# A change to a kernel

A Trainium2 kernel in raw Bass. Each change is traced through the code before it is run; then its result is given, and at the end why.

## The inputs

The reference program's inputs, by name, type and shape:

~~~text
L0_attn_x: float32 [4, 1024, 256]
L0_attn_Wq: float32 [256, 256]
L0_attn_bq: float32 [256]
L0_attn_Wk: float32 [256, 256]
L0_attn_bk: float32 [256]
L0_attn_Wv: float32 [256, 256]
L0_attn_bv: float32 [256]
L0_attn_Wo: float32 [256, 256]
L0_attn_bo: float32 [256]
L0_ffn_w_gate: float32 [8, 256]
L0_ffn_W1: float32 [8, 256, 1024]
L0_ffn_b1: float32 [8, 1024]
L0_ffn_W2: float32 [8, 1024, 256]
L0_ffn_b2: float32 [8, 256]
L1_attn_h_filter: float32 [4, 256]
L1_attn_g_filter: float32 [4, 256]
L1_attn_h_synth: float32 [4, 256]
L1_attn_g_synth: float32 [4, 256]
L1_attn_norm_gamma: float32 [256]
L1_attn_norm_beta: float32 [256]
L1_ffn_gate_w: float32 [8, 256]
L1_ffn_w1: float32 [8, 256, 256]
L1_ffn_b1: float32 [8, 256]
L1_ffn_w2: float32 [8, 256, 256]
L1_ffn_b2: float32 [8, 256]
~~~

## The kernel

This version passes the check below. Parts that the changes do not touch are left out, as marked.

~~~python
from contextlib import ExitStack
import concourse.bass as bass
from concourse import mybir
FP32 = mybir.dt.float32
BF16 = mybir.dt.bfloat16
I32 = mybir.dt.int32
ALU = mybir.AluOpType
ACT = mybir.ActivationFunctionType
AX = mybir.AxisListType
P = 128
B, S, D = 4, 1024, 256
N = B * S
H, HD = 16, 16
KC = D // P
NT = N // P
TB = S // P
E = 8
NH = B * H
L1, L2 = S // 2, S // 4
HALF = 512
# ... lines 21 to 23 left out
RING = 3
MAXROWS = 2
SLOTS = 4
class Mem:
    uses = {}
    def __init__(self, nc, stack):
        self.nc, self.stack, self.sems = nc, stack, []
    def clear(self):
        for sem in self.sems:
            self.nc.gpsimd.sem_clear(sem)
    @staticmethod
    def label(name):
        n = Mem.uses[name] = Mem.uses.get(name, -1) + 1
        return f"{name}_{n}" if n else name
    def sb(self, name, shape, dt=FP32):
        return self.stack.enter_context(self.nc.sbuf_tensor(self.label(name), shape, dt))
    def ps(self, name, shape=(P, HALF), dt=FP32):
        return self.stack.enter_context(self.nc.psum_tensor(self.label(name), list(shape), dt))
    def sem(self, name):
        self.sems.append(self.stack.enter_context(self.nc.semaphore(self.label(name))))
        return self.sems[-1]
def wait_from(eng, sem, value):
    if not isinstance(value, int) or value > 0:
        eng.wait_ge(sem, value)
def wait_apart(eng, spare, sem, value):
    if not isinstance(value, int) or value > 0:
        eng.wait_ge(sem, value)
        eng.sem_inc(spare, 1)
# ... lines 52 to 64 left out
    c.ident = mem.sb("ident", [P, P])
# ... lines 66 to 83 left out
def stage_project(nc, a, c):
    CH = HALF
    with ExitStack() as stack:
        mem = Mem(nc, stack)
        w = mem.sb("w_qkv", [P, KC, 3 * D])
        bias = mem.sb("b_qk", [P, 2, KC])
        bv = mem.sb("bv_all", [P, D])
        xt = [mem.sb(f"xt{u}", [P, KC, CH]) for u in range(2)]
# ... lines 92 to 102 left out
        spare_p = mem.sem("a_spare")
        stored = [mem.sem(f"a_stored{u}") for u in range(4)]
        with nc.Block() as block:
            @block.sync
            def _(sp):
                sp.dma_start(w[:, :, :], a.wqkv.rearrange("(c p) n -> p c n", p=P)).then_inc(loaded_w, 16)
                sp.dma_start(bias[:, :, :], a.bqk).then_inc(loaded_w, 16)
                sp.dma_start(bv[:, :], a.bv.partition_broadcast(P)).then_inc(loaded_w, 16)
# ... lines 111 to 141 left out
            def _(act):
                def evacuate(b):
                    for u in range(2):
# ... lines 145 to 149 left out
                        for m in range(4):
# ... lines 151 to 153 left out
                            nc.scalar.activation(full[m % 2][:, :], pq[m][:, :], ACT.Identity,
                                                 bias=bias[:, m // 2, m % 2:m % 2 + 1]).then_inc(full_ready, 1)
                            wait_from(act, stored[m], b * 32 + 16 * u)
                            nc.scalar.activation(part[m][:, 0, :], pq[m][:, :], ACT.Identity,
                                                 bias=bias[:, m // 2, m % 2:m % 2 + 1]).then_inc(part1_ready, 1)
                peeled(act, B, evacuate)
            @block.gpsimd
            def _(pool):
                def second(b):
                    for u in range(2):
                        for m in range(4):
                            wait_apart(pool, spare_p, rest_ready, b * 8 + 4 * u + m + 1)
                            nc.gpsimd.tensor_copy(part[m][:, 1, :], rest[m % 2][:, :]).then_inc(part2_ready, 1)
                peeled(pool, B, second)
            @block.vector
            def _(dve):
# ... lines 170 to 178 left out
                def split(b):
                    for u in range(2):
# ... lines 181 to 186 left out
                        for t in range(4):
                            dve.wait_ge(v_ready, b * 8 + 4 * u + t + 1)
                            nc.vector.tensor_tensor(
                                c.v[:, bass.ds(b * H, H), u * 4 + t, :],
                                pv[t][:, 0:D].rearrange("p (h r) -> p h r", h=H),
                                bv[:, :].rearrange("p (h r) -> p h r", h=H), ALU.add).then_inc(v_done, 1)
# ... lines 193 to 199 stand in the diff
        qs = mem.sb("q_stack", [STACK + MAXROWS, SLOTS, S], BF16)
        ks = mem.sb("k_stack", [STACK + MAXROWS, SLOTS, S], BF16)
# ... lines 202 to 215 left out
        spare_p = mem.sem("b_spare")
# ... lines 217 to 219 left out
        best_done = mem.sem("b_best_done")
        neg_order, parts_done = mem.sem("b_neg_order"), mem.sem("b_parts")
# ... lines 222 to 228 stand in the diff
                if not (last and u >= 2):
                    yield kt, "max0"
                if kt == ROWS_AT and not (last and u == SLOTS - 1):
                    yield kt, "rows"
# ... lines 233 to 238 left out
        def first_units():
            for at in range(PROLOGUE):
# ... lines 241 to 247 stand in the diff
                return PROLOGUE + inside
            return g * PER_GROUP + (PROLOGUE - 1 + inside)
        def bank(g, first, last, u, j):
            base = PROLOGUE if first else PROLOGUE - 1
            return ring[(base + sum(len(list(units(first, last, w))) for w in range(u)) + j) % RING]
        def groups(eng, body):
            peeled_ends(eng, GROUPS, body)
        with nc.Block() as block:
            @block.sync
            def _(sp):
                def load(g, u):
                    for dst, src, deep in ((qs, c.q_parts, True), (ks, c.k_parts, False)):
                        at = 0
                        for n in (3, 2, 1):
                            if deep:
                                rows = src[bass.ds(g * SLOTS + u, 1), :, 0:n, :]
                                rows = rows.rearrange("h r s t -> (h r) s t")
                            else:
                                rows = src[bass.ds(g * SLOTS + u, 1), :, 3 - n:4 - n, :]
                                rows = rows.rearrange("h r s t -> (h r) s t").to_broadcast([HD, n, S])
                            sp.dma_start(dst[at:at + n * HD, u, :], rows).then_inc(slot_loaded[u], 16)
# ... lines 269 to 271 left out
                def rows(u, at):
# ... lines 273 to 275 left out
                def body(g, first, last):
                    for u in range(SLOTS):
                        if first and u == 0:
                            rows(0, FIRST_ROWS)
                        if not (last and u > 0):
                            wait_from(sp, scores_ready, (g * SLOTS + u) * KT)
                            load(g + (1 if u > 0 else 0), (u + 3) % SLOTS)
# ... lines 283 to 290 stand in the diff
                nc.gpsimd.memset(ks[STACK:STACK + MAXROWS, :, :], 1.0).then_inc(init, 1)
                for j, v in enumerate(vpad):
# ... lines 293 to 297 left out
                def negate(n, u):
                    wait_apart(pool, spare_p, parts_done, n)
                    wait_apart(pool, spare_p, best_done, n + 1)
                    nc.gpsimd.tensor_scalar(neg[:, :], best[u % 2][:, :], -1.0, None, ALU.mult).then_inc(neg_order, 1)
                    wait_apart(pool, spare_p, neg_order, n * 2 + 1)
                    nc.gpsimd.tensor_copy(negp[u % 2][:, 0, :], neg[:, :]).then_inc(neg_order, 1)
                    wait_apart(pool, spare_p, neg_order, n * 2 + 2)
# ... lines 305 to 308 left out
                def body(g, first, last):
                    for u in range(SLOTS):
                        n = g * SLOTS + u
                        wait_apart(pool, spare_p, pv_done, (n - 1) * 4)
# ... lines 313 to 318 left out
            def _(pe):
                def claim(at):
                    wait_from(pe, ring_used, at - RING + 1)
# ... lines 322 to 472 left out
        self.eng, self.sem, self.count = eng, sem, 0
# ... lines 474 to 477 left out
def bcast(ap, shape):
    return ap.to_broadcast(shape)
def stage_output(nc, a, c, w2, w2_loaded):
    PAIRS, HB = TB // 2, TB // 2
    with ExitStack() as stack:
        mem = Mem(nc, stack)
# ... lines 484 to 486 left out
        at = [mem.sb(f"c_attn{u}", [P, 2, D]) for u in range(2)]
        ot = [mem.sb(f"c_attn_t{u}", [P, 2, KC, P]) for u in range(2)]
        p_tr = [mem.ps(f"c_ps_t{u}") for u in range(2)]
        p_y = [mem.ps(f"c_ps_y{u}") for u in range(2)]
# ... lines 491 to 494 left out
        summed, spare, spare_p = mem.sem("c_summed"), mem.sem("c_spare"), mem.sem("c_spare_pool")
        ao = c.ao.rearrange("p (b h) t r -> p b h t r", b=B)
        FC = w2.shape[1] // E
# ... lines 498 to 513 left out
            def _(pool):
                def add_bias(b):
                    for h in range(2):
                        wait_apart(pool, spare_p, loaded_x[h], b * 16 + 16)
                        nc.gpsimd.tensor_tensor(xin[h][:, :, :], xin[h][:, :, :],
                                                bcast(bo[:, :].unsqueeze(1), [P, HB, D]), ALU.add)\
                            .then_inc(bias_added, 1)
                pool.wait_ge(loaded_b, 16)
                peeled(pool, B, add_bias)
# ... lines 523 to 583 left out
def stage_load_stats(nc, c, src):
    HB, HALVES = TB // 2, B * 2
    with ExitStack() as stack:
        mem = Mem(nc, stack)
        loaded = [mem.sem(f"l_loaded{h}") for h in range(HALVES)]
        rows = src.rearrange("(i p) d -> p i d", p=P)
        with nc.Block() as block:
            @block.sync
            def _(sp):
                for h in range(HALVES):
                    sp.dma_start(c.y[:, h * HB:(h + 1) * HB, :], rows[:, h * HB:(h + 1) * HB, :])\
                        .then_inc(loaded[h], 16)
            @block.vector
            def _(dve):
                for h in range(HALVES):
                    dve.wait_ge(loaded[h], 16)
                    for i in range(h * HB, (h + 1) * HB):
                        row_stats(nc, c, i)
# ... lines 602 to 604 left out
        mem = Mem(nc, stack)
# ... lines 606 to 631 left out
            def _(act):
                act.wait_ge(var_ready, 1)
                nc.scalar.activation(root[:, :], var[:, :], ACT.Sqrt).then_inc(root_ready, 1)
# ... lines 635 to 638 left out
def stage_gate(nc, c, wgate, rows):
    PAIRS, HB = TB // 2, TB // 2
    with ExitStack() as stack:
        mem = Mem(nc, stack)
        wg = mem.sb("g_w", [P, KC, E])
        st = [mem.sb(f"g_rows{u}", [P, HB, D]) for u in range(2)]
        xt = [mem.sb(f"g_rows_t{u}", [P, 2, KC, P]) for u in range(2)]
# ... lines 646 to 655 left out
        with nc.Block() as block:
            @block.sync
            def _(sp):
                sp.dma_start(wg[:, :, :], wgate.rearrange("(c p) e -> p c e", p=P)).then_inc(loaded_w, 16)
                def store(b):
                    for h in range(2):
                        sp.wait_ge(ready, b * PAIRS + 2 * h + 2)
                        sp.dma_start(halves[bass.ds(b, 1), h, :, :, :].rearrange("b p t d -> (b p) t d"),
                                     st[h][:, :, :]).then_inc(stored[h], 16)
                peeled(sp, B, store)
                for h in range(2):
                    sp.wait_ge(stored[h], 16 * B)
# ... lines 668 to 715 left out
            def _(act):
                def copy_logits(i, s):
                    act.wait_ge(gated, i + 1)
                    wait_from(act, logits_turned, i - 1)
                    nc.scalar.activation(lt[s % 2][:, :, :].rearrange("e j n -> e (j n)"), p_lt[s % 2][0:E, 0:2 * P],
                                         ACT.Copy).then_inc(lt_copied, 1)
                def copy(b, first, last):
                    for s in range(PAIRS):
                        act.wait_ge(turned, b * PAIRS + s + 1)
                        wait_from(act, gated, b * PAIRS + s - 1)
                        nc.scalar.activation(xt[s % 2][:, :, :, :].rearrange("p j c n -> p (j c n)"),
                                             p_tr[s % 2][:, :], ACT.Copy).then_inc(copied, 1)
                        if not (first and s == 0):
                            copy_logits(b * PAIRS + s - 1, (s - 1) % 2)
# ... lines 730 to 736 stand in the diff
        DEEP = 8
        names = ("ex", "pr", "pr2", "eq", "cand", "oh1", "oh2", "mask", "incl", "pos", "prod")
# ... lines 739 to 746 left out
        iota_t = mem.sb("e_iota_t", [P, tiles])
        token = mem.sb("e_token", [P, NT])
        small = {n: mem.sb(f"e_{n}", [P, NT]) for n in ("mx", "sm", "rc", "w1", "w2", "cm", "slot")}
        sloti = mem.sb("e_sloti", [P, NT], I32)
        hi_i = mem.sb("e_hi_i", [P, NT], I32)
        hi = mem.sb("e_hi", [P, 2, NT])
        value = mem.sb("e_value", [P, 2, NT, 2])
# ... lines 754 to 761 stand in the diff
        p_r, p_n, p_m = mem.ps("e_ps_rank"), mem.ps("e_ps_totals"), mem.ps("e_ps_map")
        made, shifted, ex_done = mem.sem("e_made"), mem.sem("e_shifted"), mem.sem("e_ex")
# ... lines 764 to 767 left out
        with nc.Block() as block:
            @block.sync
            def _(sp):
                for b in range(B):
                    sp.dma_start(sums[b * S:(b + 1) * S, :], rows[b * S:(b + 1) * S, :]).then_inc(sums_copied, 16)
                sp.wait_ge(sums_copied, 16 * B)
# ... lines 774 to 788 left out
            def _(act):
                act.wait_ge(shifted, 1)
                nc.scalar.activation(t["ex"][:, :, :], t["ex"][:, :, :], ACT.Exp).then_inc(ex_done, 1)
                if late_loads is not None:
                    late_loads(act)
            @block.vector
            def _(dve):
# ... lines 796 to 798 left out
                def wide(x):
# ... lines 800 to 810 left out
                v.tensor_tensor(t["ex"][:, :, :], lg, wide(small["mx"]), ALU.subtract).then_inc(shifted, 1)
# ... lines 812 to 816 left out
                link(v.tensor_reduce(small["w1"][:, :], t["pr"][:, :, :], axis=AX.X, op=ALU.max))
# ... lines 818 to 820 left out
                link(v.tensor_reduce(small["w2"][:, :], t["pr2"][:, :, :], axis=AX.X, op=ALU.max))
# ... lines 822 to 826 left out
                for e in range(E):
                    scan = v.tensor_tensor_scan(out=t["incl"][:, :, e], data0=unit[:, :], data1=totals[:, :, e],
                                                initial=0.0, op0=ALU.mult, op1=ALU.add)
                    link(scan)
                link(v.tensor_tensor(t["pos"][:, :, :].rearrange("p i e -> p (i e)"), p_r[:, 0:G],
                                     t["incl"][:, :, :].rearrange("p i e -> p (i e)"), ALU.add))
# ... lines 833 to 845 stand in the diff
                    link(v.scalar_tensor_tensor(out=cnt["drop"][:, :], in0=cnt["start"][:, :], scalar=float(P),
                                                in1=cnt["drop"][:, :], op0=ALU.mult, op1=ALU.add))
                link(v.tensor_tensor(t["pos"][:, :, :], t["pos"][:, :, :], per_expert(cnt["drop"]), ALU.add))
                for k, onehot in enumerate((t["oh1"], t["oh2"])):
                    link(v.tensor_tensor(t["prod"][:, :, :], t["pos"][:, :, :], onehot[:, :, :], ALU.mult))
                    link(v.tensor_reduce(small["slot"][:, :], t["prod"][:, :, :], axis=AX.X, op=ALU.add))
                    link(v.tensor_copy(sloti[:, :], small["slot"][:, :]))
                    link(v.tensor_scalar(hi_i[:, :], sloti[:, :], 7, None, ALU.arith_shift_right))
# ... lines 854 to 863 stand in the diff
                def outer_products(g, first, last):
                    for u in range(DEEP):
                        i, k = g * (DEEP // 2) + u // 2, u % 2
                        wait_from(dve, mapped, g * DEEP + u - (DEEP - 1))
                        v.tensor_scalar(oh_lo[u][:, :], iota_p[:, :], lo[:, k, bass.ds(i, 1)], None, ALU.is_equal)
                        v.scalar_tensor_tensor(
                            out=oh_hi[u][:, :, :], in0=bcast(iota_t[:, :].unsqueeze(1), [P, 2, tiles]),
                            scalar=hi[:, k, bass.ds(i, 1)],
                            in1=bcast(value[:, k, bass.ds(i, 1), :].rearrange("p i a -> p (i a)").unsqueeze(2),
                                      [P, 2, tiles]),
                            op0=ALU.is_equal, op1=ALU.mult).then_inc(hi_done, 1)
# ... lines 875 to 894 left out
def stage_experts(nc, c, tiles, fixed, F, w1, w2, b1, b2, func, rows, sums):
    FC = F // P
    HW = min(F, HALF)
    STEP, AHEAD = (2, 2) if fixed is None else (2 * fixed, fixed)
    with ExitStack() as stack:
        mem = Mem(nc, stack)
        ig = [mem.sb(f"m_ig{u}", [P, 1], I32) for u in range(AHEAD)]
        isc = [mem.sb(f"m_is{u}", [P, 1], I32) for u in range(2)]
        xg = [mem.sb(f"m_x{u}", [P, D]) for u in range(AHEAD)]
        xt = [mem.sb(f"m_xt{u}", [P, KC, P]) for u in range(2)]
        hs = [mem.sb(f"m_h{u}", [P, F]) for u in range(2)]
        ht = [mem.sb(f"m_ht{u}", [P, FC, P]) for u in range(2)]
        ys = [mem.sb(f"m_y{u}", [P, D]) for u in range(2)]
        p_x, p_y = mem.ps("m_ps_x"), mem.ps("m_ps_y")
# ... lines 909 to 911 left out
        idx_g, idx_s = mem.sem("m_idx_g"), mem.sem("m_idx_s")
        gathered = [mem.sem(f"m_gathered{u}") for u in range(AHEAD)]
        added = [mem.sem(f"m_added{u}") for u in range(2)]
        x_turned, x_copied = mem.sem("m_x_turned"), mem.sem("m_x_copied")
        h_made, biased, act_done = mem.sem("m_h_made"), mem.sem("m_biased"), mem.sem("m_act_done")
        h_turned, h_copied = mem.sem("m_h_turned"), mem.sem("m_h_copied")
        y_made, y_biased, y_scaled = mem.sem("m_y_made"), mem.sem("m_y_biased"), mem.sem("m_y_scaled")
        spare_p = mem.sem("m_spare")
        halves = F // HW
        with nc.Block() as block:
# ... lines 922 to 924 left out
            def _(pool):
                def gather(t, u):
                    wait_apart(pool, spare_p, idx_g, t + 1)
                    pool.indirect_dma_start(out=xg[u][:, :], out_offset=None, in_=rows,
                                            in_offset=bass.IndirectOffsetOnAxis(ap=ig[u][:, :], axis=0))\
                        .then_inc(gathered[u], 16)
                def add(t, u):
                    wait_apart(pool, spare_p, idx_s, t + 1)
                    wait_apart(pool, spare_p, y_scaled, t + 1)
                    pool.indirect_dma_start(out=sums, out_offset=bass.IndirectOffsetOnAxis(ap=isc[u][:, :], axis=0),
                                            in_=ys[u][:, :], in_offset=None, bounds_check=N - 1, oob_is_err=False,
                                            compute_op=ALU.add).then_inc(added[u], 16)
                for u in range(AHEAD):
                    gather(u, u)
                def body(g, first, last):
                    t = g * STEP
                    for u in range(STEP):
# ... lines 942 to 946 left out
                        if fixed is None:
                            wait_apart(pool, spare_p, added[u % 2], before[u % 2])
                        elif u - 1 in (0, fixed):
                            wait_apart(pool, spare_p, added[0], before[0])
                            wait_apart(pool, spare_p, added[1], before[1])
                        add(t + u - 1, (u - 1) % 2)
                steps(pool, body)
                if fixed is None:
                    pool.wait_ge(added[0], 8 * tiles)
                add(tiles - 1, 1)
                for u in range(2):
                    pool.wait_ge(added[u], 8 * tiles)
            @block.tensor
            def _(pe):
                def turn_x(g, u):
                    t, a = g * STEP + u, u % AHEAD
                    pe.wait_ge(gathered[a], g * (STEP // AHEAD * 16) + (u // AHEAD * 16 + 16))
                    wait_from(pe, x_copied, t)
                    for k in range(KC):
                        mm = nc.tensor.transpose(p_x[:, k * P:(k + 1) * P], xg[a][:, k * P:(k + 1) * P], c.ident[:, :])
                    mm.then_inc(x_turned, 1)
                owner = [pe.alloc_register(Mem.label("owner_pe")) for u in range(2)]
# ... lines 969 to 975 left out
                def first_product(t, u, e):
                    pe.wait_ge(x_copied, t + 1)
                    for half in range(halves):
                        wait_from(pe, biased, t * halves + (half - BUFS * halves + 1))
                        for k in range(KC):
                            mm = nc.tensor.matmul(p_hs[u % BUFS][:, half * HW:(half + 1) * HW], xt[u][:, k, :],
                                                  w1[:, bass.ds(e * KC + k, 1), half * HW:(half + 1) * HW]
                                                  .rearrange("p a f -> p (a f)"),
                                                  start=(k == 0), stop=(k == KC - 1))
                        mm.then_inc(h_made, 1)
# ... lines 986 to 993 left out
                def second_product(t, u, e):
                    wait_from(pe, y_biased, t)
                    for f in range(FC):
                        if f % (HW // P) == 0:
                            pe.wait_ge(h_copied, t * halves + f // (HW // P) + 1)
                        mm = nc.tensor.matmul(p_y[:, 0:D], ht[u][:, f, :],
                                              w2[:, bass.ds(e * FC + f, 1), :].rearrange("p a d -> p (a d)"),
                                              start=(f == 0), stop=(f == FC - 1))
                    mm.then_inc(y_made, 1)
# ... lines 1003 to 1018 left out
            def _(act):
                def scale_y(t, u):
                    act.wait_ge(y_biased, t + 1)
                    nc.scalar.activation(ys[u][:, :], ys[u][:, :], ACT.Copy, scale=c.gains[:, bass.ds(t, 1)])\
                        .then_inc(y_scaled, 1)
                def copy_x(t, u):
                    act.wait_ge(x_turned, t + 1)
                    wait_from(act, h_made, (t - 1) * halves)
                    nc.scalar.activation(xt[u][:, :, :].rearrange("p c n -> p (c n)"), p_x[:, 0:D], ACT.Identity)\
                        .then_inc(x_copied, 1)
                def body(g, first, last):
                    t = g * STEP
                    for u in range(STEP):
                        for half in range(halves):
                            act.wait_ge(biased, (t + u) * halves + half + 1)
                            span = hs[u % 2][:, half * HW:(half + 1) * HW]
                            nc.scalar.activation(span, span, func).then_inc(act_done, 1)
# ... lines 1036 to 1043 left out
            def _(dve):
                owner = [dve.alloc_register(Mem.label("owner_dve")) for u in range(2)]
# ... lines 1046 to 1052 left out
                def gather_indices(t, u):
                    nc.vector.tensor_copy(ig[u][:, :], c.gather[:, bass.ds(t, 1)]).then_inc(idx_g, 1)
                def bias_h(t, u, e):
                    wait_from(dve, h_turned, (t - 1) * halves)
                    for half in range(halves):
                        dve.wait_ge(h_made, t * halves + half + 1)
# ... lines 1059 to 1062 left out
                def copy_h(t, u):
                    wait_from(dve, y_made, t - 1)
# ... lines 1065 to 1068 left out
                def bias_y(t, u, e):
                    dve.wait_ge(y_made, t + 1)
                    wait_from(dve, added[u], (t - u) * 8)
                    nc.vector.tensor_copy(isc[u][:, :], c.scatter[:, bass.ds(t, 1)]).then_inc(idx_s, 1)
                    nc.vector.tensor_tensor(ys[u][:, :], p_y[:, 0:D], b2[:, bass.ds(e, 1), :]
                                            .rearrange("p a d -> p (a d)"), ALU.add).then_inc(y_biased, 1)
                def body(g, first, last):
                    t = g * STEP
                    for u in range(STEP):
                        bias_h(t + u, u % 2, expert(g, u))
                        if not (last and u >= STEP - AHEAD):
                            gather_indices(t + u + AHEAD, u % AHEAD)
# ... lines 1081 to 1085 left out
                for u in range(AHEAD):
                    gather_indices(u, u)
# ... lines 1088 to 1093 stand in the diff
        mem = Mem(nc, stack)
        p_tr = [mem.ps(f"t_ps{u}") for u in range(4)]
        ready, turned, copied = mem.sem("t_ready"), mem.sem("t_turned"), mem.sem("t_copied")
        PAIRS = [(0, 2), (1, 3), (4, 6), (5, 7)]
        with nc.Block() as block:
            @block.vector
            def _(dve):
                nc.vector.memset(c.xe[:, :, :, L1:L1 + 2], 0.0)
                nc.vector.memset(c.xo[:, :, :, 0:1], 0.0)
                with dve.Fori(0, B) as b:
                    for t in range(TB):
                        normalised(nc, c, c.x2[:, bass.ds(b * TB + t, 1), :].rearrange("p a d -> p (a d)"),
                                   b * TB + t).then_inc(ready, 1)
# ... lines 1107 to 1119 left out
            def _(act):
                with act.Fori(0, B) as b:
                    for s, pair in enumerate(PAIRS):
                        act.wait_ge(turned, b * len(PAIRS) + s + 1)
                        dst, at = (c.xe, 0) if s % 2 == 0 else (c.xo, 1)
                        at += (pair[0] // 2) * P
                        nc.scalar.activation(
                            dst[:, :, bass.ds(b, 1), at:at + 2 * P].rearrange("p c b n -> p (c b) n"),
                            p_tr[s][:, :].rearrange("p (c n) -> p c n", c=KC), ACT.Copy).then_inc(copied, 1)
        mem.clear()
def stage_wavelet(nc, a, c):
    with ExitStack() as stack:
        mem = Mem(nc, stack)
# ... lines 1133 to 1169 left out
        def part(x, at, n, step=1):
            return lambda k: x[:, k, :, at:at + (n - 1) * step + 1:step]
        def of_batch(x, b, at, n, step=1):
            return lambda k: x[:, k, b, at:at + (n - 1) * step + 1:step]
        with nc.Block() as block:
            @block.sync
            def _(sp):
                sp.dma_start(fil[:, :, :, :], a.filters).then_inc(loaded, 16)
            @block.gpsimd
            def _(pool):
                nc.gpsimd.memset(blocks[:, :], 1.0).then_inc(made, 1)
                pool.wait_ge(made, 1)
                bl = blocks[:, :].rearrange("p (h r) -> p h r", r=HD)
                nc.gpsimd.affine_select(out=bl, in_=bl, compare_op=ALU.is_ge, fill=0.0, base=0,
                                        pattern=[[-HD, P // HD], [0, HD]], channel_multiplier=1).then_inc(made, 1)
                pool.wait_ge(made, 2)
                nc.gpsimd.affine_select(out=bl, in_=bl, compare_op=ALU.is_ge, fill=0.0, base=HD - 1,
                                        pattern=[[HD, P // HD], [0, HD]], channel_multiplier=-1).then_inc(made, 1)
            @block.vector
            def _(dve):
# ... lines 1190 to 1281 left out
                def tiles(b):
# ... lines 1283 to 1298 left out
            def _(act):
                def first_tap(dst, src, scalar, sem):
                    nc.scalar.activation(dst, src, ACT.Copy, scale=scalar).then_inc(sem, 1)
                def diagonals(n, count, scalar):
                    for k in range(KC):
                        for j in range(count):
                            last = nc.scalar.activation(diag[:, k, n + j, :], c.ident[:, :], ACT.Copy,
                                                        scale=scalar(j)(k))
# ... lines 1307 to 1429 left out
def stage_affine(nc, a, c, weight_loads):
    HB = TB // 2
    with ExitStack() as stack:
        mem = Mem(nc, stack)
# ... lines 1434 to 1438 left out
        with nc.Block() as block:
            @block.sync
            def _(sp):
                sp.dma_start(beta[:, :], a.beta.partition_broadcast(P)).then_inc(loaded_b, 16)
                sp.dma_start(gamma[:, :], a.gamma.partition_broadcast(P)).then_inc(loaded, 16)
            @block.scalar
            def _(act):
                weight_loads(act)
            @block.gpsimd
            def _(pool):
                pool.wait_ge(loaded_b, 16)
                with pool.Fori(0, B * 2) as h:
                    part = c.x2[:, bass.ds(h * HB, HB), :]
                    nc.gpsimd.tensor_tensor(part, part, bcast(beta[:, :].unsqueeze(1), [P, HB, D]), ALU.add)\
                        .then_inc(moved, 1)
            @block.vector
            def _(dve):
                def flat(x, i):
                    return x[:, bass.ds(i, 1), :].rearrange("p a d -> p (a d)")
                def scale(i):
                    nc.vector.scalar_tensor_tensor(out=flat(c.y, i), in0=flat(c.y, i), scalar=c.mean[:, bass.ds(i, 1)],
                                                   in1=gamma[:, :], op0=ALU.subtract, op1=ALU.mult).then_inc(scaled, 1)
                def add(i):
                    dve.wait_ge(scaled, i + 1)
                    nc.vector.scalar_tensor_tensor(out=flat(c.y, i), in0=flat(c.y, i), scalar=c.rstd[:, bass.ds(i, 1)],
                                                   in1=flat(c.x2, i), op0=ALU.mult, op1=ALU.add).then_inc(summed, 1)
# ... lines 1465 to 1479 left out
def stage_store(nc, c, out):
    HB, HALVES, BUFS = TB // 2, B * 2, 4
    with ExitStack() as stack:
        mem = Mem(nc, stack)
# ... lines 1484 to 1486 left out
        rows = out.rearrange("(i p) d -> p i d", p=P)
        with nc.Block() as block:
            @block.vector
            def _(dve):
                for h in range(HALVES):
                    wait_from(dve, stored[h % BUFS], 16 * (h // BUFS))
                    for t in range(HB):
                        last = normalised(nc, c, st[h % BUFS][:, t, :], h * HB + t)
                    last.then_inc(ready, 1)
            @block.sync
            def _(sp):
                for h in range(HALVES):
                    sp.wait_ge(ready, h + 1)
                    sp.dma_start(rows[:, h * HB:(h + 1) * HB, :], st[h % BUFS][:, :, :]).then_inc(stored[h % BUFS], 16)
                for u in range(BUFS):
                    sp.wait_ge(stored[u], 16 * (HALVES // BUFS))
class Names:
    pass
def build(nc, a, out):
    Mem.uses = {}
    c = Names()
    def dram(name, shape, dt=FP32):
        return nc.dram_tensor(name, shape, dt).ap()
    c.q_parts, c.k_parts = dram("q_parts", [NH, HD, PARTS, S], BF16), dram("k_parts", [NH, HD, PARTS, S], BF16)
# ... lines 1511 to 1518 stand in the diff
        stage_constants(nc, mem, c)
        c.six = mem.sb("six", [P, NT, 6])
# ... lines 1521 to 1524 left out
        c.gather = mem.sb("gather", [P, most], I32)
        c.scatter = mem.sb("scatter", [P, most], I32)
        c.gains = mem.sb("gains", [P, most])
# ... lines 1528 to 1537 stand in the diff
            c.probs = flat[:, half:2 * half].rearrange("p (t s) -> p t s", t=TB)
# ... lines 1539 to 1567 stand in the diff
            c.y = m.sb("y", [P, NT, D])
            c.x2 = m.sb("x2", [P, NT, D])
            with ExitStack() as inner2:
                m2 = Mem(nc, inner2)
                c.xe = m2.sb("x_even", [P, KC, B, L1 + 2])
                c.xo = m2.sb("x_odd", [P, KC, B, L1 + 2])
                stage_load_stats(nc, c, sums[0])
# ... lines 1575 to 1578 left out
            w1 = m.sb("w1_1", [P, E * KC, D])
            w2 = m.sb("w2_1", [P, E * KC, D])
            b1 = m.sb("b1_1", [P, E, D])
            b2 = m.sb("b2_1", [P, E, D])
            loaded = m.sem("loaded_1")
            def weight_loads(act):
                act.dma_start(w1[:, :, :], a.w1_1.rearrange("e (c p) f -> p (e c) f", p=P)).then_inc(loaded, 16)
                act.dma_start(w2[:, :, :], a.w2_1.rearrange("e (c p) f -> p (e c) f", p=P)).then_inc(loaded, 16)
                act.dma_start(b1[:, :, :], a.b1_1.partition_broadcast(P)).then_inc(loaded, 16)
                act.dma_start(b2[:, :, :], a.b2_1.partition_broadcast(P)).then_inc(loaded, 16)
# ... lines 1589 to 1594 left out
                def _(pe):
                    pe.wait_ge(loaded, 64)
                @block.vector
                def _(dve):
                    dve.wait_ge(loaded, 64)
# ... lines 1600 to 1603 left out
def kernel(**inputs):
# ... lines 1605 to 1607 left out
    g = {k: np.asarray(v) for k, v in inputs.items()}
    J = S // (2 * P)
    x = g["L0_attn_x"].reshape(B, J, P, 2, D).transpose(0, 1, 3, 2, 4).reshape(N, D)
    taps = np.stack([g["L1_attn_" + n] for n in ("h_filter", "g_filter", "h_synth", "g_synth")])
    arrays = {
        "x": x, "xt": x.T,
# ... lines 1614 to 1620 stand in the diff
        "gate_1": g["L1_ffn_gate_w"].T, "w1_1": g["L1_ffn_w1"].transpose(0, 2, 1), "b1_1": g["L1_ffn_b1"],
        "w2_1": g["L1_ffn_w2"].transpose(0, 2, 1), "b2_1": g["L1_ffn_b2"],
# ... lines 1623 to 1633 left out
    rows = r.results[0]["out_rows"]
    return rows.reshape(B, J, 2, P, D).transpose(0, 1, 3, 2, 4).reshape(B, S, D)
~~~

## The check

Each version is built for the chip and then run in the instruction-level simulator with its race detector on. The run must end, and the outputs must be finite and agree with the reference within bounds. A version can fail by a data race, a semaphore race, a deadlock, NaN or inf, wrong values, a read of memory that it has not written, or a refusal by the build. The simulator fills memory that was never written with NaN and refuses most reads of bytes that still belong to an earlier tile. The race detector takes semaphore waits and drains, with what follows from them, as order. Queue order serves between TensorE's matmuls and transposes, except in the row-tile case below; on another engine it does not order a compute instruction's write after an earlier compute instruction's read, whatever the distance. It also counts as data races, when nothing orders them, two engines on one PSUM bank and 32-partition quadrant, reads included; two matmuls from different row tiles of one tiling mode into one bank and quadrant; and two Pool instructions in which different Q7 cores both read or both write the same 16 partitions, the cores being counted from each operand's start partition. A wait on an engine's compute instruction covers its earlier compute instructions. Most reads of SBUF or PSUM bytes last written under another tensor's name are refused, padding included.

## Change 1, to the kernel above

~~~diff
--- before.py
+++ after.py
@@ -193,7 +193,7 @@
                 dve.wait_ge(loaded_w, 48)
                 peeled(dve, B, split)
         mem.clear()
-def stage_attention(nc, a, c, w1, w1_loaded):
+def stage_attention(nc, a, c):
     KT = TB
     with ExitStack() as stack:
         mem = Mem(nc, stack)
@@ -222,7 +222,6 @@
         v_copied, pv_done, o_copied = mem.sem("b_v"), mem.sem("b_pv"), mem.sem("b_o")
         rec_done = mem.sem("b_rec")
         GROUPS = NH // SLOTS
-        w1_chunks = a.w1_0.rearrange("e (c p) f -> (e c) p f", p=P)
         FOLD_AT, ROWS_AT = 4, 2
         def units(first, last, u):
             for kt in range(KT):
@@ -241,7 +240,7 @@
                 n = at - (at > FIRST_ROWS)
                 yield (at, None, 0, 0) if at == FIRST_ROWS else (at, n // (2 * KT), n % (2 * KT) // 2, n % 2)
         PER_GROUP = SLOTS * (2 * KT + 2)
-        assert PER_GROUP % RING == 0 and GROUPS == w1.shape[1]
+        assert PER_GROUP % RING == 0
         def count_before(g, first, last, u):
             inside = sum(len(list(units(first, last, w))) for w in range(u))
             if first:
@@ -283,8 +282,6 @@
                         for j, (_, kind) in enumerate(units(first, last, u)):
                             if kind == "rows":
                                 rows((u + 1) % SLOTS, count_before(g, first, last, u) + j)
-                    sp.dma_start(w1[:, bass.ds(g, 1), :], w1_chunks[bass.ds(g, 1), :, :]
-                                 .rearrange("n p f -> p n f")).then_inc(w1_loaded, 16)
                 groups(sp, body)
             @block.gpsimd
             def _(pool):
@@ -730,7 +727,7 @@
                 peeled_ends(act, B, copy)
                 copy_logits(NT // 2 - 1, (NT // 2 - 1) % 2)
         mem.clear()
-def stage_route(nc, c, tiles, fixed, rows, sums, late_loads=None):
+def stage_route(nc, c, tiles, fixed, rows, sums, late_loads=None, wide=1):
     with ExitStack() as stack:
         mem = Mem(nc, stack)
         G = NT * E
@@ -754,8 +751,9 @@
         lo = mem.sb("e_lo", [P, 2, NT])
         cnt = {n: mem.sb(f"e_{n}", [P, E]) for n in ("need", "endt", "start", "drop")}
         need_i = mem.sb("e_need_i", [P, E], I32)
-        own = mem.sb("e_own", [P, tiles, E - 1])
-        ownf = mem.sb("e_ownf", [P, tiles])
+        owners, unit_rows = tiles // wide, wide * P
+        own = mem.sb("e_own", [P, owners, E - 1])
+        ownf = mem.sb("e_ownf", [P, owners])
         oh_lo = [mem.sb(f"e_oh_lo{u}", [P, P]) for u in range(DEEP)]
         oh_hi = [mem.sb(f"e_oh_hi{u}", [P, 2, tiles]) for u in range(DEEP)]
         table = mem.sb("e_table", [P, 2, tiles])
@@ -833,13 +831,14 @@
                 link(v.tensor_tensor(t["pos"][:, :, :], t["pos"][:, :, :], totals[:, :, :], ALU.subtract))
                 count = t["incl"][:, NT - 1, :]
                 if fixed is None:
-                    link(v.tensor_scalar(need_i[:, :], count, float(P - 1), None, ALU.add))
-                    link(v.tensor_scalar(need_i[:, :], need_i[:, :], 7, None, ALU.arith_shift_right))
+                    link(v.tensor_scalar(need_i[:, :], count, float(unit_rows - 1), None, ALU.add))
+                    link(v.tensor_scalar(need_i[:, :], need_i[:, :], unit_rows.bit_length() - 1, None,
+                                         ALU.arith_shift_right))
                     link(v.tensor_copy(cnt["need"][:, :], need_i[:, :]))
                     link(v.tensor_tensor_scan(out=cnt["endt"][:, :], data0=unit[:, 0:E], data1=cnt["need"][:, :],
                                               initial=0.0, op0=ALU.mult, op1=ALU.add))
                     link(v.tensor_tensor(cnt["start"][:, :], cnt["endt"][:, :], cnt["need"][:, :], ALU.subtract))
-                    link(v.tensor_scalar(cnt["drop"][:, :], cnt["start"][:, :], float(P), None, ALU.mult))
+                    link(v.tensor_scalar(cnt["drop"][:, :], cnt["start"][:, :], float(unit_rows), None, ALU.mult))
                 else:
                     link(v.tensor_scalar(cnt["start"][:, :], iota_e[:, :], float(fixed), None, ALU.mult))
                     link(v.tensor_scalar(cnt["drop"][:, :], count, float(fixed * P), float(4 * N), ALU.is_gt, ALU.mult))
@@ -854,10 +853,10 @@
                     link(v.tensor_copy(hi[:, k, :], hi_i[:, :]))
                     link(v.scalar_tensor_tensor(out=lo[:, k, :], in0=hi[:, k, :], scalar=-float(P),
                                                 in1=small["slot"][:, :], op0=ALU.mult, op1=ALU.add))
-                link(v.tensor_tensor(own[:, :, :], bcast(iota_t[:, :].unsqueeze(2), [P, tiles, E - 1]),
-                                     bcast(cnt["start"][:, 1:E].unsqueeze(1), [P, tiles, E - 1]), ALU.is_ge))
+                link(v.tensor_tensor(own[:, :, :], bcast(iota_t[:, 0:owners].unsqueeze(2), [P, owners, E - 1]),
+                                     bcast(cnt["start"][:, 1:E].unsqueeze(1), [P, owners, E - 1]), ALU.is_ge))
                 link(v.tensor_reduce(ownf[:, :], own[:, :, :], axis=AX.X, op=ALU.add))
-                link(v.tensor_copy(c.owner[:, 0:tiles], ownf[:, :]))
+                link(v.tensor_copy(c.owner[:, 0:owners], ownf[:, :]))
                 for k, gain in enumerate((small["w1"], small["w2"])):
                     link(v.tensor_copy(value[:, k, :, 0], token[:, :]))
                     link(v.tensor_copy(value[:, k, :, 1], gain[:, :]))
@@ -1088,6 +1087,155 @@
                 load_owner(0, 0)
                 steps(dve, body)
                 bias_y(tiles - 1, 1, expert(tiles // STEP - 1, STEP - 1))
+        mem.clear()
+def stage_experts_wide(nc, c, tiles, F, w1, w2, b2, func, rows, sums):
+    FC, T = F // P, 2 * P
+    BANKS = FC // 2
+    with ExitStack() as stack:
+        mem = Mem(nc, stack)
+        ig = [[mem.sb(f"m_ig{u}{j}", [P, 1], I32) for j in range(2)] for u in range(2)]
+        isc = [[mem.sb(f"m_is{u}{j}", [P, 1], I32) for j in range(2)] for u in range(2)]
+        w1s = [mem.sb(f"m_w1{u}", [P, KC * F + FC]) for u in range(2)]
+        xg = [mem.sb(f"m_x{u}", [P, 2, D]) for u in range(2)]
+        xt = [mem.sb(f"m_xt{u}", [P, KC, T]) for u in range(2)]
+        ht = [mem.sb(f"m_ht{u}", [P, FC, T]) for u in range(2)]
+        ys = [mem.sb(f"m_y{u}", [P, 2, D]) for u in range(2)]
+        p_x = mem.ps("m_ps_x")
+        p_h = [mem.ps(f"m_ps_h{n}") for n in range(BANKS)]
+        p_y = [mem.ps(f"m_ps_y{u}") for u in range(2)]
+        idx_g, idx_s = mem.sem("m_idx_g"), mem.sem("m_idx_s")
+        w1_loaded = [mem.sem(f"m_w1_loaded{u}") for u in range(2)]
+        gathered = [mem.sem(f"m_gathered{u}") for u in range(2)]
+        added = [mem.sem(f"m_added{u}") for u in range(2)]
+        x_turned, x_copied = mem.sem("m_x_turned"), mem.sem("m_x_copied")
+        h_made, act_done = mem.sem("m_h_made"), mem.sem("m_act_done")
+        y_made, y_biased, y_scaled = mem.sem("m_y_made"), mem.sem("m_y_biased"), mem.sem("m_y_scaled")
+        spare_p, spare_sp = mem.sem("m_spare"), mem.sem("m_spare_sp")
+        assert tiles % 2 == 1
+        def sequence(eng, tile):
+            tile(0, 0, 0, False)
+            with eng.Fori(0, (tiles - 3) // 2) as g:
+                for u in (1, 0):
+                    tile(g * 2 + 2 - u, u, g + 1 - u, False)
+            tile(tiles - 2, 1, (tiles - 3) // 2, False)
+            tile(tiles - 1, 0, (tiles - 1) // 2, True)
+        with nc.Block() as block:
+            @block.sync
+            def _(sp):
+                owner = sp.alloc_register(Mem.label("owner_sp"))
+                def tile(t, u, n, last):
+                    wait_apart(sp, spare_sp, h_made, t * BANKS - BANKS)
+                    sp.reg_load(owner, c.owner[0:1, bass.ds(t, 1)])
+                    e = sp.snap(owner, min_val=0, max_val=E - 1)
+                    sp.dma_start(w1s[u][:, :], w1[bass.ds(e, 1), :, :].rearrange("e p f -> (e p) f"))\
+                        .then_inc(w1_loaded[u], 16)
+                sequence(sp, tile)
+            @block.gpsimd
+            def _(pool):
+                def gather(t, u):
+                    for j in range(2):
+                        wait_apart(pool, spare_p, idx_g, t * 2 + j + 1)
+                        pool.indirect_dma_start(out=xg[u][:, j, :], out_offset=None, in_=rows,
+                                                in_offset=bass.IndirectOffsetOnAxis(ap=ig[u][j][:, :], axis=0))\
+                            .then_inc(gathered[u], 16)
+                def add(t, u, n):
+                    wait_apart(pool, spare_p, added[1 - u], n * 32 + u * 32)
+                    for j in range(2):
+                        wait_apart(pool, spare_p, idx_s, t * 2 + j + 1)
+                        wait_apart(pool, spare_p, y_scaled, t * 2 + j + 1)
+                        pool.indirect_dma_start(out=sums, out_offset=bass.IndirectOffsetOnAxis(ap=isc[u][j][:, :], axis=0),
+                                                in_=ys[u][:, j, :], in_offset=None, bounds_check=N - 1,
+                                                oob_is_err=False, compute_op=ALU.add).then_inc(added[u], 16)
+                def tile(t, u, n, last):
+                    if not (isinstance(t, int) and t >= tiles - 2):
+                        gather(t + 2, u)
+                    add(t, u, n)
+                gather(0, 0)
+                gather(1, 1)
+                sequence(pool, tile)
+                pool.wait_ge(added[0], (tiles + 1) // 2 * 32)
+                pool.wait_ge(added[1], tiles // 2 * 32)
+            @block.tensor
+            def _(pe):
+                owner = pe.alloc_register(Mem.label("owner_pe"))
+                def turn_x(t, u, n):
+                    pe.wait_ge(gathered[u], n * 32 + 32)
+                    wait_from(pe, x_copied, t)
+                    for k in range(KC):
+                        for j in range(2):
+                            at = k * T + j * P
+                            mm = nc.tensor.transpose(p_x[:, at:at + P], xg[u][:, j, k * P:(k + 1) * P], c.ident[:, :])
+                    mm.then_inc(x_turned, 1)
+                def first_product(t, u, n):
+                    pe.wait_ge(x_copied, t + 1)
+                    pe.wait_ge(w1_loaded[u], n * 16 + 16)
+                    for f in range(FC):
+                        if f % 2 == 0:
+                            wait_from(pe, act_done, t * FC - FC + f + 2)
+                        for k in range(KC):
+                            at = k * F + f * P
+                            mm = nc.tensor.matmul(p_h[f // 2][:, f % 2 * T:(f % 2 + 1) * T], w1s[u][:, at:at + P],
+                                                  xt[u][:, k, :], start=(k == 0), stop=(k == KC - 1))
+                        if f % 2 == 1:
+                            mm.then_inc(h_made, 1)
+                def second_product(t, u, e):
+                    wait_from(pe, y_biased, t * 2 - 2)
+                    for j in range(2):
+                        for f in range(FC):
+                            if j == 0:
+                                pe.wait_ge(act_done, t * FC + f + 1)
+                            mm = nc.tensor.matmul(p_y[u][:, j * D:(j + 1) * D], ht[u][:, f, j * P:(j + 1) * P],
+                                                  w2[:, bass.ds(e * FC + f, 1), :].rearrange("p a d -> p (a d)"),
+                                                  start=(f == 0), stop=(f == FC - 1))
+                        mm.then_inc(y_made, 1)
+                def tile(t, u, n, last):
+                    first_product(t, u, n)
+                    pe.reg_load(owner, c.owner[0:1, bass.ds(t, 1)])
+                    if not last:
+                        turn_x(t + 1, 1 - u, n + u)
+                    second_product(t, u, pe.snap(owner, min_val=0, max_val=E - 1))
+                turn_x(0, 0, 0)
+                sequence(pe, tile)
+            @block.scalar
+            def _(act):
+                def tile(t, u, n, last):
+                    for f in range(FC):
+                        if f % 2 == 0:
+                            act.wait_ge(h_made, t * BANKS + f // 2 + 1)
+                        nc.scalar.activation(ht[u][:, f, :], p_h[f // 2][:, f % 2 * T:(f % 2 + 1) * T], func,
+                                             bias=w1s[u][:, KC * F + f:KC * F + f + 1]).then_inc(act_done, 1)
+                    for j in range(2):
+                        act.wait_ge(y_biased, t * 2 + j + 1)
+                        nc.scalar.activation(ys[u][:, j, :], ys[u][:, j, :], ACT.Copy,
+                                             scale=c.gains[:, bass.ds(t * 2 + j, 1)]).then_inc(y_scaled, 1)
+                sequence(act, tile)
+            @block.vector
+            def _(dve):
+                owner = dve.alloc_register(Mem.label("owner_dve"))
+                def gather_indices(t, u):
+                    for j in range(2):
+                        nc.vector.tensor_copy(ig[u][j][:, :], c.gather[:, bass.ds(t * 2 + j, 1)]).then_inc(idx_g, 1)
+                def copy_x(t, u):
+                    dve.wait_ge(x_turned, t + 1)
+                    nc.vector.tensor_copy(xt[u][:, :, :].rearrange("p c n -> p (c n)"), p_x[:, :]).then_inc(x_copied, 1)
+                def tile(t, u, n, last):
+                    if not last:
+                        copy_x(t + 1, 1 - u)
+                    if not (isinstance(t, int) and t >= tiles - 2):
+                        gather_indices(t + 2, u)
+                    dve.reg_load(owner, c.owner[0:1, bass.ds(t, 1)])
+                    e = dve.snap(owner, min_val=0, max_val=E - 1)
+                    wait_from(dve, added[u], n * 32)
+                    for j in range(2):
+                        nc.vector.tensor_copy(isc[u][j][:, :], c.scatter[:, bass.ds(t * 2 + j, 1)]).then_inc(idx_s, 1)
+                        dve.wait_ge(y_made, t * 2 + j + 1)
+                        nc.vector.tensor_tensor(ys[u][:, j, :], p_y[u][:, j * D:(j + 1) * D],
+                                                b2[:, bass.ds(e, 1), :].rearrange("p a d -> p (a d)"),
+                                                ALU.add).then_inc(y_biased, 1)
+                for u in range(2):
+                    gather_indices(u, u)
+                copy_x(0, 0)
+                sequence(dve, tile)
         mem.clear()
 def stage_to_channels(nc, c):
     with ExitStack() as stack:
@@ -1511,8 +1659,9 @@
     rows = [dram(f"rows{n}", [N, D]) for n in range(2)]
     sums = [dram(f"sums{n}", [N, D]) for n in range(2)]
     F0 = 4 * D
-    most = N * 2 // P + E - 1
-    most += most % 2
+    WIDE = 2
+    units = (N * 2 + E * (WIDE * P - 1)) // (WIDE * P)
+    most = units * WIDE
     CAP = int(1.25 * N / E) // P
     with ExitStack() as stack:
         mem = Mem(nc, stack)
@@ -1528,10 +1677,9 @@
         c.owner = mem.sb("owner", [P, most], I32)
         with ExitStack() as inner:
             m = Mem(nc, inner)
-            w1 = m.sb("w1", [P, E * KC, F0])
             w2 = m.sb("w2", [P, E * (F0 // P), D])
             late = m.sb("biases", [P, E * (F0 + D)])
-            w1_loaded, w2_loaded, b_loaded = m.sem("w1_loaded"), m.sem("w2_loaded"), m.sem("b_loaded")
+            w2_loaded, b_loaded = m.sem("w2_loaded"), m.sem("b_loaded")
             flat = w2[:, :, :].rearrange("p f d -> p (f d)")
             half = E * (F0 // P) * D // 2
             c.v = flat[:, 0:half].rearrange("p (n t r) -> p n t r", n=NH, t=TB)
@@ -1539,29 +1687,26 @@
             c.y = flat[:, half:2 * half].rearrange("p (i d) -> p i d", d=D)
             c.ao = late[:, 0:NH * TB * HD].rearrange("p (n t r) -> p n t r", n=NH, t=TB)
             stage_project(nc, a, c)
-            stage_attention(nc, a, c, w1, w1_loaded)
+            stage_attention(nc, a, c)
             FC = F0 // P
             stage_output(nc, a, c, w2, w2_loaded)
             stage_rstd(nc, c)
-            b1 = late[:, 0:E * F0].rearrange("p (e f) -> p e f", e=E)
             b2 = late[:, E * F0:E * (F0 + D)].rearrange("p (e d) -> p e d", e=E)
             stage_gate(nc, c, a.gate_0, rows[0])
             def late_loads(act):
-                act.dma_start(b1, a.b1_0.partition_broadcast(P)).then_inc(b_loaded, 16)
                 act.dma_start(b2, a.b2_0.partition_broadcast(P)).then_inc(b_loaded, 16)
                 for e in range(E // 2, E):
                     act.dma_start(w2[:, e * FC:(e + 1) * FC, :], a.w2_0[e].rearrange("(f p) d -> p f d", p=P))\
                         .then_inc(w2_loaded, 16)
-            stage_route(nc, c, most, None, rows[0], sums[0], late_loads)
+            stage_route(nc, c, most, None, rows[0], sums[0], late_loads, WIDE)
             with nc.Block() as block:
                 @block.tensor
                 def _(pe):
-                    pe.wait_ge(w1_loaded, 16 * E * KC)
                     pe.wait_ge(w2_loaded, 16 * E)
                 @block.vector
                 def _(dve):
-                    dve.wait_ge(b_loaded, 32)
-            stage_experts(nc, c, most, None, F0, w1, w2, b1, b2, ACT.Gelu, rows[0], sums[0])
+                    dve.wait_ge(b_loaded, 16)
+            stage_experts_wide(nc, c, units, F0, a.w1_0, w2, b2, ACT.Gelu, rows[0], sums[0])
             m.clear()
         with ExitStack() as inner:
             m = Mem(nc, inner)
@@ -1614,7 +1759,10 @@
         "wqkv": np.concatenate([g["L0_attn_W" + n].T for n in "qkv"], axis=1),
         "bqk": np.stack([g["L0_attn_b" + n].reshape(KC, P) for n in "qk"]).transpose(2, 0, 1),
         "bv": g["L0_attn_bv"], "wo": g["L0_attn_Wo"].T, "bo": g["L0_attn_bo"],
-        "gate_0": g["L0_ffn_w_gate"].T, "w1_0": g["L0_ffn_W1"], "b1_0": g["L0_ffn_b1"],
+        "gate_0": g["L0_ffn_w_gate"].T,
+        "w1_0": np.concatenate([
+            g["L0_ffn_W1"].reshape(E, KC, P, 4 * D).transpose(0, 2, 1, 3).reshape(E, P, KC * 4 * D),
+            g["L0_ffn_b1"].reshape(E, 4 * D // P, P).transpose(0, 2, 1)], axis=2),
         "w2_0": g["L0_ffn_W2"], "b2_0": g["L0_ffn_b2"],
         "filters": taps.reshape(4, 4, KC, P).transpose(3, 2, 0, 1),
         "gamma": g["L1_attn_norm_gamma"], "beta": g["L1_attn_norm_beta"],
~~~

### Trace

1. The hunks in order.
   - `stage_attention` loses `w1` and `w1_loaded`, the chunk view, half of an assert, and the SP load at the end of each group.
   - `stage_route` gains `wide=1`, `owners`, `unit_rows`, a new shift count and multiplier, and smaller `own`/`ownf`.
   - `stage_experts_wide` is new: 5 PSUM names, two-deep SBUF buffers, per-expert w1 streaming.
   - `build` sets `units`, `most`, drops `w1`, `b1` and a semaphore, and lowers the wait to 16.
   - The host packs W1 and b1 into `w1_0`.

2. Sizes. N=4096, so `units` = (8192 + 8*255)//256 = 10232//256 = 39 and `most` = 78. The worst case of sum ceil(c/256) with sum 8192 is floor((8192+2040)/256) = 39, so every slot fits. 39 is odd, so `assert tiles % 2 == 1` holds. Before, `most` was 64+7 = 71, rounded to 72. In `stage_route`, `tiles`=78 gives `p_r`, `p_m` no printed change; a table of 2*78 = 156 columns fits 512.

3. The name `wide`. `stage_route` now has a parameter `wide=1`, and the dve body still holds `def wide(x):`. Does the nested function break `owners = tiles // wide`? The `def wide` sits inside `def _(dve)`, so it is local to that function; `tiles // wide` is evaluated in the outer scope with the integer 2. `unit_rows` is computed outside too. Inside dve only `unit_rows` and `owners` are used. The shadowing is harmless.

4. Route arithmetic. `need` = (count+255)>>8, with `unit_rows.bit_length() - 1` = 8 for 256. For wide=1, 128 gives 7, as before. `drop` = start*256. `hi` and `lo` still split by 128, so a slot at start*256 falls in column 2*start: matches `t * 2 + j`. `own` compares iota 0..38 with starts in units. Its later read of `c.owner[0:1, ds(t,1)]` has t up to 38, written by 0:39. Starts of experts past the end give an owner up to 7, in range. `iota_t` has 78 columns and `iota_t[:, 0:owners]` is a slice. The second route call keeps wide=1, so owners = tiles.

5. Space. `w1` was 16*1024*4 = 65536 bytes per partition. The wide stage adds `w1s` 2*(2048+8)*4 = 16448, `xg` 4096, `xt` 2*2*256*4 = 4096, `ht` 2*8*256*4 = 16384, `ys` 4096: about 45 KiB, against the earlier experts buffers of roughly 20 KiB plus `w1` 64 KiB. Net smaller. `late` is unchanged. PSUM: `p_x` 1 + `p_h` 4 + `p_y` 2 = 7 banks of 8, plus nothing known to stay open.

6. Fresh bytes under another name. `b1` no longer fills `late[:, 0:E*F0]`, where `c.ao` lives; does anything read it? `b2` is at E*F0 onward and is loaded. `w1` was only read in the old experts stage. `w2` keeps its 16*E wait. `b_loaded` has one DMA left, and `dve.wait_ge(b_loaded, 16)` matches.

7. `sequence` at tiles=39. Calls: tile 0 (u=0,n=0); the loop has (39-3)//2 = 18 trips with t = 2g+1 (u=1,n=g) and 2g+2 (u=0,n=g+1), covering 1..36; then `tile(37, 1, 18)` and `tile(38, 0, 19)`. All 39 covered. n = t//2 holds in each: 37//2=18, 38//2=19.

8. SP. `wait_apart(sp, spare_sp, h_made, t*BANKS - BANKS)`: w1s[u] for t overwrites that of t-2. The wait needs h_made >= 4(t-1), all first products of t-2 done by PE. But ACT also reads `w1s[u][:, KC*F+f]` as bias for t-2. Is that read ordered before the DMA? h_made of tile t-2 at 4(t-1) says the first-product matmuls are done, not the activations. The last activations, f=6 and 7, of tile t-2 begin only after h_made reaches exactly 4(t-2)+4 = 4(t-1). The DMA for t is released by the same value.

9. Does anything else hold the DMA? On SP, `reg_load` of `c.owner` does not depend on ACT. The SP wait for tile 2 is h_made >= 4. ACT for tile 0 waits h_made >= 4 for f=6, then reads `w1s[0][:, 2048+6]` and `2048+7`. SP at h_made >= 4 starts the DMA over `w1s[0][:, :]`, 2056 columns, which include 2054 and 2055. No wait on `act_done` stands on SP. The PE's increment to 4 does follow `wait_from(pe, act_done, t*8 - 8 + f + 2)`: for tile 0, f=6, this is 0, so it says nothing. For a general t-2 it is act_done >= 8(t-2), that is, tile t-3's activations done. So tile t-2's activations stay unordered.

10. Could the order come through another route? A value of h_made of 4(t-1) is the only wait, and PE's earlier waits before that increment were gathered, x_copied, w1_loaded, act_done up to the previous tile, and those of the preceding second product. Within tile 0, `first_product` waits on none of tile 0's act_done. So even activations f=0..5 lack an order. The read of the bias in SBUF by ACT and the DMA write to the same bytes are therefore a write after read between two queues with nothing between. The first such pair is at t=2. Both sides become runnable on one event, so they meet on an ordinary schedule.

11. The remaining places, briefly.
   - `isc` and `ys`: dve waits `added[u] >= n*32`, the adds of t-2; two adds of 16 each, n earlier tiles of that parity. Closes.
   - `add` waits `added[1-u] >= n*32 + u*32`: for t=1, u=1, n=0: 32, tile 0's adds done; for t=2, u=0, n=1: 32. Closes, so accumulates are serial between tiles. Within a tile, j=0 and j=1 are in flight together into `sums`; both halves belong to one expert, whose tokens are distinct, with dropped rows out of bounds. The index values of padding are not printed here; the old code likewise left the adds within its pairs to waits in left-out lines.
   - `ig[u]`: rewritten for t+2 after `copy_x(t+1)`, which waits x_turned >= t+2. PE's `turn_x(t+1)` follows `turn_x(t)`, which waited gathered[u] >= 32(n+1), so the gathers of t are done. Closes.
   - `xg[u]` for t+2: Pool waits idx_g 2(t+2)+j+1, which follows copy_x(t+1), hence transposes of t+1 and t. Closes.
   - `p_x` needs x_copied >= t: closes. `xt[1-u]` for t+1 was last read by tile t-1's products, before `turn_x(t+1)` in PE order. Closes.
   - `p_h` bank f//2 waits act_done >= 8(t-1)+f+2, the two activations in that bank. Closes. ACT waits h_made for the pair, so PE is off the bank.
   - `p_y[u]`: j=1 matmuls write columns 256..511 of bank u while dve, after y_made = 2t+1, reads columns 0..255 of the same bank. PE goes on at once to j=1 with no wait between. That is a PSUM bank conflict on the same quadrants at tile 0, certain in structure.
   - `ht[u]` for t+2: ACT waited h_made, which PE raises after second_product(t) and the first product of t+1. Closes.

12. Ranking. The `p_y` overlap appears first: in tile 0, `wait_ge(y_made, 1)` frees VectorE while 8 matmuls still fill the other half of that bank. The `w1s` bias overwrite follows at tile 2. Both are accesses that no wait orders, before any value is compared. The forecast is a data race, with the shared `p_y` bank as the first meeting.

Verdict before the run: it fails with a data race (chance of passing: 3 in 100).

### Result

The version failed with a data race.

~~~text
RaceCondition: Single-core race (core 0)
WRITE(m_w10) without proper synchronization with prior op READ(m_w10) which is Activation instruction #720, but this WRITE is only synchronized with Activation instructions through #719. The current op is SDMA packets on HWDGE queue of SP (qSPDynamicHW) engines 0,1,2,3,4,5,6,7,8,9,10,11,12,13,14,15 (#512 on engine 0).
Prior Instruction I-6236 : ACT Activation wait:S[m_h_made]>=1 out=[dt.float32@m_ht0_set:[[2048, 128], [1, 256]]] in=[dt.float32@m_ps_h0_set:[[512, 128], [1, 256]], dt.float32@m_w10_set+2048:[[2056, 128], [1, 1]], 1, 0] func=ActivationFunctionType.Gelu  update:S[m_act_done]++1
Current Instruction I-5340 :  SP DMACopy out=[dt.float32@m_w10_set:[[2056, 128], [1, 2056]], R64[SP_bcreg0_lo:SP_bcreg0_hi]] in=[dt.float32@in_w1_0_set:R[SP_tmp_5338][[2056, 128], [1, 2056]], R64[SP_bcreg0_lo:SP_bcreg0_hi]] queue=qSPDynamicHW mode=Copy oob_is_err=True cce_op=AluOpType.bypass single_packet=False ant_dge_precooked=True  update:S[m_w1_loaded0]+=16
~~~

## Trying a fix

Steps 8 to 10 found this: the SP load for t=2 overwrites `m_w10` while Activation #720, tile 0's f=0 (`h_made` >= 1, bias at column 2048), is uncovered; ACT is known only through #719. SP needs `act_done`. Step 11's `p_y` bank overlap is mended too.

~~~diff
--- before.py
+++ after.py
@@ -1125,5 +1125,5 @@
                 owner = sp.alloc_register(Mem.label("owner_sp"))
                 def tile(t, u, n, last):
-                    wait_apart(sp, spare_sp, h_made, t * BANKS - BANKS)
+                    wait_apart(sp, spare_sp, act_done, t * FC - FC)
                     sp.reg_load(owner, c.owner[0:1, bass.ds(t, 1)])
                     e = sp.snap(owner, min_val=0, max_val=E - 1)
@@ -1229,5 +1229,5 @@
                     for j in range(2):
                         nc.vector.tensor_copy(isc[u][j][:, :], c.scatter[:, bass.ds(t * 2 + j, 1)]).then_inc(idx_s, 1)
-                        dve.wait_ge(y_made, t * 2 + j + 1)
+                        dve.wait_ge(y_made, t * 2 + 2)
                         nc.vector.tensor_tensor(ys[u][:, j, :], p_y[u][:, j * D:(j + 1) * D],
                                                 b2[:, bass.ds(e, 1), :].rearrange("p a d -> p (a d)"),
~~~

`act_done` >= 8(t-1) covers every bias read of tile t-2 and, through ACT's `h_made` waits, its first-product matmuls. `y_made` >= 2t+2 keeps VectorE off the `p_y` bank until both halves are written; PE's j=1 half needs nothing from VectorE, so no cycle forms. No space is added. The risk left is in the unrun expert stages: the paired accumulating adds, routing values with 78 columns, or left-out lines. Chance of passing: 84 in 100.

The patched version passed the check.

The run confirms both waits together, untested on a chip. The patch cures the fault: `act_done` covers the last bias reads. It gives up two overlaps: SP's reload with the activations of tile t-2, and VectorE's first-half bias add with PE's j=1 matmuls. The `p_y` hunk was not tested alone. That overlap could also be closed in `second_product`, by a wait on `y_biased` before j=1.

## Why change 1 failed

By the check's text a wait orders what it covers, with what follows from it. SP's wait for `h_made` >= 4(t-1) covers the first-product matmuls of tile t-2 and, through PE's waits on `act_done`, ScalarE's reads up to tile t-3, but not those of tile t-2. Before the change the expert stage reloaded neither weights nor biases: `w1` and `b1` stayed resident for all experts. A chip could be harmed too: the Trainium skill's architecture overview calls unsynchronised access to the same memory a real hazard, and late activations could take another tile's bias. No chip run shows it.

The trace in hindsight. Steps 8 to 10 decided it; step 10's "even activations f=0..5 lack an order" includes the reported read.

Step 12 is false in "The `p_y` overlap appears first" and in the overwrite that "follows at tile 2": t=2's DMA is released at `h_made` 4, and `y_made` can reach 1 only after `act_done` 8, which itself needs `h_made` 4. Step 1's "5 PSUM names" is false: three names, seven tensors. Step 5's "about 45 KiB" is 45120 bytes, 44.1 KiB.

The `p_y` overlap of step 11 was in the failing code but no run reported it. The patched version lacks it: VectorE waits for `y_made` >= 2t+2, after both halves of the bank are written. Step 11's remark that the old adds were left "to waits in left-out lines" is false: the waits on `added` are printed in the old `body`, though the line that sets `before` is left out.

To carry over. When a buffer is reloaded, list every engine that reads any part of it, and check that the reload is ordered, directly or through other waits, after the last read of each. To tell when the reload can start, use the semaphore value that releases it, not its tile number.
